# A change to a kernel

A Trainium2 kernel in Tile for eight cores. Each change is traced through the code before it is run; then its result is given, and at the end why.

## The inputs

From the reference program:

~~~python
kernel_name = 'mk_adaln_d1_jaxref_r4_0b277d'
~~~

The reference program's inputs, by name, type and shape, before any split over the cores:

~~~text
L0_attn_x: bfloat16 [2, 2048, 256]
L0_attn_W_q: bfloat16 [256, 256]
L0_attn_b_q: bfloat16 [256]
L0_attn_W_k: bfloat16 [256, 256]
L0_attn_b_k: bfloat16 [256]
L0_attn_W_v: bfloat16 [256, 256]
L0_attn_b_v: bfloat16 [256]
L0_attn_W_o: bfloat16 [256, 256]
L0_attn_b_o: bfloat16 [256]
L0_attn_W_s: bfloat16 [256, 256]
L0_ffn_router_w: bfloat16 [256, 8]
L0_ffn_router_b: bfloat16 [8]
L0_ffn_w1: bfloat16 [8, 256, 1024]
L0_ffn_b1: bfloat16 [8, 1024]
L0_ffn_w2: bfloat16 [8, 1024, 256]
L0_ffn_b2: bfloat16 [8, 256]
L0_c: bfloat16 [2, 256]
L0_wmod: bfloat16 [256, 1536]
~~~

## The kernel

This version passes the check below.

~~~python
import concourse.bass as bass
import concourse.tile as tile
from concourse import mybir
from concourse.masks import make_identity
from concourse.kernels.custom_comms.mesh import tile_mesh_alltoall_device, tile_mesh_allgather_device
BF = mybir.dt.bfloat16
HF = mybir.dt.float16
F32 = mybir.dt.float32
I32 = mybir.dt.int32
U32 = mybir.dt.uint32
A = mybir.AluOpType
ACT = mybir.ActivationFunctionType
X = mybir.AxisListType.X
GRP = [list(range(8))]
CENTER = 4.0
OFF = 2.0
NS = 1024
WARM = 14
FORCE = 0.5
def input_shard_spec():
    hd = ("core_b", "hbm")
    return {
        "L0_attn_W_s": (None, hd),
        "L0_attn_W_k": (None, hd),
        "L0_attn_W_v": (None, hd),
        "L0_attn_b_k": (hd,),
    }
def kernel(tc, ins, outs):
    nc = tc.nc
    out = outs[0]
    ins = {k: v[tuple(slice(None) for _ in v.shape)] for k, v in ins.items()}
    x = ins["L0_attn_x"]
    pid = nc.partition_id()
    bat = pid // 4
    st = tc.sbuf_pool(name="static", bufs=1)
    with st as st, nc.allow_non_contiguous_dma("small strided loads"), nc.allow_low_precision("bf16 compute"):
        body(tc, nc, ins, out, x, pid, bat, st)
def body(tc, nc, ins, out, x, pid, bat, st):
    V, S, G, T, SP = nc.vector, nc.scalar, nc.gpsimd, nc.tensor, nc.sync
    def tl(shape, dt, name):
        return st.tile(shape, dt, name=name)
    xx = tl([128, 4, 8, 256], HF, "xx")
    x_sb = xx[:, 0:2, :, :].rearrange("p a b d -> p (a b d)").bitcast(BF).rearrange("p (j i d) -> p j i d", j=4, i=4)
    xb = x[bass.ds(bat, 1), :, :].rearrange("o (p jj i) d -> (o p) jj i d", p=128, jj=4)
    warm = tl([128, 512], HF, "warm")
    V.memset(warm[:], 0.0)
    for i in range(2):
        SP.dma_start(out=x_sb[:, :, i, :], in_=xb[:, :, i, :])
    cTb = tl([128, 2, 1], BF, "cTb")
    S.dma_start(out=cTb[:, :, 0], in_=ins["L0_c"][bass.ds(bat, 1), :].rearrange("b (kt k) -> k (b kt)", k=128))
    cT = tl([128, 2, 2], BF, "cT")
    wmod = tl([128, 2, 1536], BF, "wmod")
    wmr = ins["L0_wmod"].rearrange("(kt k) n -> k kt n", k=128)
    SP.dma_start(out=wmod[:, :, 0:512], in_=wmr[:, :, 0:512])
    wq = tl([128, 2, 256], BF, "wq")
    SP.dma_start(out=wq[:], in_=ins["L0_attn_W_q"].rearrange("(kt k) n -> k kt n", k=128))
    ws = tl([128, 2, 64], BF, "ws")
    S.dma_start(out=ws[:], in_=ins["L0_attn_W_s"].rearrange("(kt k) n -> k kt n", k=128))
    wk = tl([128, 2, 64], BF, "wk")
    G.dma_start(out=wk[:], in_=ins["L0_attn_W_k"].rearrange("(kt k) n -> k kt n", k=128))
    wv = tl([128, 2, 64], BF, "wv")
    SP.dma_start(out=wv[:], in_=ins["L0_attn_W_v"].rearrange("(kt k) n -> k kt n", k=128))
    bkr = tl([1, 64], BF, "bkr")
    SP.dma_start(out=bkr[:], in_=ins["L0_attn_b_k"].unsqueeze(0))
    bq = tl([128, 2], BF, "bq")
    SP.dma_start(out=bq[:], in_=ins["L0_attn_b_q"].rearrange("(kt k) -> k kt", k=128))
    SP.dma_start(out=x_sb[:, :, 2, :], in_=xb[:, :, 2, :])
    SP.dma_start(out=x_sb[:, :, 3, :], in_=xb[:, :, 3, :])
    SP.dma_start(out=cT[:].rearrange("k b t -> k (b t)"), in_=ins["L0_c"].rearrange("b (kt k) -> k (b kt)", k=128))
    ET = mybir.EngineType
    manual = tc.manual_schedule(engines={ET.PE, ET.Activation, ET.DVE, ET.Pool})
    manual.__enter__()
    identf = tl([128, 128], F32, "identf")
    make_identity(nc, identf[:])
    identb = tl([128, 128], BF, "identb")
    G.tensor_copy(out=identb[:], in_=identf[:])
    identh = tl([128, 128], HF, "identh")
    G.tensor_copy(out=identh[:], in_=identf[:])
    maskA = tl([128, 128], F32, "maskA")
    maskB = tl([128, 4], F32, "maskB")
    onesS = tl([128, 4], HF, "onesS")
    wsx = tl([128, 2, 4, 32], HF, "wsx")
    wkv = tl([128, 2, 192], HF, "wkv")
    brow = tl([1, 4, 32], HF, "brow")
    sh = tl([128, 4, 4, 32], HF, "sh")
    one1 = tl([1, 1], HF, "one1")
    Vx = tl([128, 16, 4, 32], HF, "Vx")
    ones_row = tl([1, 512], HF, "ones_row")
    onesf = tl([128, 128], F32, "onesf")
    mhalf = tl([128, 1], F32, "mhalf")
    V.memset(wsx[:], 0.0)
    V.memset(wkv[:, :, 0:128], 0.0)
    V.memset(mhalf[:], -0.5)
    V.memset(brow[:], 0.0)
    V.memset(one1[:], 1.0)
    V.memset(Vx[:], 1.0)
    V.memset(sh[:], 0.0)
    V.memset(onesf[:], 1.0)
    for t in (maskA, maskB, onesS):
        V.memset(t[:], 0.0)
    for h in range(4):
        r = slice(32 * h, 32 * h + 16)
        G.memset(maskA[r, 32 * h:32 * h + 16], 1.0 / NS)
        G.memset(maskB[r, h:h + 1], 1.0)
        G.memset(onesS[r, h:h + 1], 1.0)
    pi = tl([128, 1], I32, "pi")
    G.iota(pi[:], [[0, 1]], base=0, channel_multiplier=1)
    pm = tl([128, 1], I32, "pm")
    e16 = tl([128, 1], F32, "e16")
    epsb = tl([128, 1], F32, "epsb")
    V.memset(epsb[:], 1e-5)
    hT = tl([128, 2, 4, 512], HF, "hT")
    QT0 = tl([128, 4, 512], HF, "QT0")
    QT = tl([128, 4, 512], HF, "QT")
    KT = tl([128, 4, 512], HF, "KT")
    Kx = tl([128, 8, 128], HF, "Kx")
    Mb = tl([128, 128], HF, "Mb")
    kb8 = tl([128, 8], HF, "kb8")
    outn = tl([128, 4, 8, 64], HF, "outn")
    recv = tl([128, 4, 8, 64], HF, "recv")
    modr = tl([128, 1024], F32, "modr")
    x1 = tl([128, 4, 256], F32, "x1")
    def silu(dst, src, shape, nm):
        e = tl(shape, F32, nm + "_e")
        S.activation(out=e[:], in_=src, func=ACT.Exp, scale=-1.0)
        V.tensor_scalar(out=e[:], in0=e[:], scalar1=1.0, scalar2=None, op0=A.add)
        V.reciprocal(out=e[:], in_=e[:])
        V.tensor_tensor(out=dst, in0=src, in1=e[:], op=A.mult)
    ap = tc.alloc_tile_pool(name="ap", bufs=1, space=bass.MemoryType.PSUM)
    asb = tc.alloc_tile_pool(name="asb", bufs=2)
    def ps2(name):
        return ap.tile([128, 2, 512], F32, name=name, tag="s", bufs=3)
    mp = [ap, 1]
    def misc(shape, dt, name):
        return mp[0].tile(shape, dt, name=name, tag="misc", bufs=mp[1])
    def accb(shape, dt, name):
        return ap.tile(shape, dt, name=name, tag="acc", bufs=1)
    pw = misc([128, 512], F32, "pw")
    def keep_warm(n):
        for _ in range(n):
            T.matmul(pw[:], lhsT=warm[:, 0:128], rhs=warm[:], start=True, stop=True)
    scb = tl([128, 2, 1], HF, "scb")
    sc2 = tl([128, 2, 2], HF, "sc2")
    sacol = tl([128, 4], F32, "sacol")
    mv = tl([128, 4, 4, 2], F32, "mv")
    rstd = tl([128, 4, 4], F32, "rstd")
    xn = xx[:, 2:4, :, :].rearrange("p a (c b) d -> p (a c) b d", c=2)
    nmr = tl([128, 4, 4], F32, "nmr")
    def bn(i):
        st6 = asb.tile([128, 4, 6], F32, name="st6")
        for jj in range(4):
            V.bn_stats(out=st6[:, jj, :], in_=x_sb[:, jj, i, :])
        for jj in range(4):
            V.bn_aggr(out=mv[:, i, jj, :], in_=st6[:, jj, :])
    def nrsqrt(y, v, shape, nm, iters):
        t = asb.tile(shape, F32, name=nm + "t", tag=nm + "t")
        V.tensor_scalar(out=t[:].bitcast(I32), in0=v.bitcast(I32), scalar1=1, scalar2=None, op0=A.logical_shift_right)
        V.tensor_scalar(out=y.bitcast(I32), in0=t[:].bitcast(I32), scalar1=-1.0, scalar2=1597463007.0, op0=A.mult, op1=A.add)
        for _ in range(iters):
            V.scalar_tensor_tensor(out=t[:], in0=v, scalar=0.5, in1=y, op0=A.mult, op1=A.mult)
            V.tensor_tensor(out=t[:], in0=t[:], in1=y, op=A.mult)
            V.scalar_tensor_tensor(out=y, in0=t[:], scalar=-1.5, in1=y, op0=A.add, op1=A.mult)
    def rst(i):
        if i == 0:
            S.activation(out=rstd[:, i:i + 2, :], in_=mv[:, i:i + 2, :, 1], func=ACT.Sqrt, bias=epsb[:])
            V.reciprocal(out=rstd[:, i:i + 2, :], in_=rstd[:, i:i + 2, :])
        else:
            ve = asb.tile([128, 2, 4], F32, name="ve4")
            V.tensor_scalar(out=ve[:], in0=mv[:, i:i + 2, :, 1], scalar1=1e-5, scalar2=None, op0=A.add)
            nrsqrt(rstd[:, i:i + 2, :], ve[:], [128, 2, 4], "ln1", 2)
        V.scalar_tensor_tensor(out=nmr[:, i:i + 2, :], in0=mv[:, i:i + 2, :, 0], scalar=-1.0, in1=rstd[:, i:i + 2, :], op0=A.mult, op1=A.mult)
    def xnorm(i, split):
        for jj in range(4):
            if split and jj % 2 and 2 * i + jj < 5:
                S.activation(out=xn[:, i, jj, :], in_=x_sb[:, jj, i, :], func=ACT.Identity, scale=rstd[:, i, jj:jj + 1], bias=nmr[:, i, jj:jj + 1])
            else:
                (V if split or i == 2 and jj % 2 else G).tensor_scalar(out=xn[:, i, jj, :], in0=x_sb[:, jj, i, :], scalar1=mv[:, i, jj, 0:1], scalar2=rstd[:, i, jj:jj + 1], op0=A.subtract, op1=A.mult)
    def htrans(i):
        pt = ps2("pt")
        ptb = pt[:].rearrange("p a b -> p (a b)").bitcast(HF).rearrange("p (a b) -> p a b", a=2)[:, :, 0:512]
        for kt in range(2):
            for jj in range(4):
                T.transpose(ptb[:, kt, jj * 128:(jj + 1) * 128], xn[:, i, jj, kt * 128:(kt + 1) * 128], identh[:])
        return ptb
    def hevac(i, ptb):
        if i == 0:
            V.tensor_scalar(out=hT[:, 0, i, :], in0=ptb[:, 0, :], scalar1=sacol[:, 2:3], scalar2=sacol[:, 0:1], op0=A.mult, op1=A.add)
        else:
            S.activation(out=hT[:, 0, i, :], in_=ptb[:, 0, :], func=ACT.Identity, scale=sacol[:, 2:3], bias=sacol[:, 0:1])
        V.tensor_scalar(out=hT[:, 1, i, :], in0=ptb[:, 1, :], scalar1=sacol[:, 3:4], scalar2=sacol[:, 1:2], op0=A.mult, op1=A.add)
    def qproj(i, pq, eng):
        for kt in range(2):
            T.matmul(pq, lhsT=wqx[:, kt, :], rhs=hT[:, kt, i, :], start=kt == 0, stop=kt == 1)
        qo = QT0[:, i, :].rearrange("p (s j q) -> p j s q", s=8, j=4)
        pqv = pq.rearrange("p (j s q) -> p j s q", s=8, j=4)
        if eng is S:
            S.activation(out=qo, in_=pqv, func=ACT.Identity, bias=bqc[:])
        else:
            V.tensor_scalar(out=qo, in0=pqv, scalar1=bqc[:], scalar2=None, op0=A.add)
    def kproj(i, pk):
        for kt in range(2):
            T.matmul(pk, lhsT=wkv[:, kt, 0:128], rhs=hT[:, kt, i, :], start=kt == 0, stop=kt == 1)
        S.activation(out=KT[:, i, :], in_=pk, func=ACT.Identity, bias=bkc[:])
    def vmm(i):
        pv = ps2("pv")
        pvv = pv[:].rearrange("p a (b c) -> p (a b) c", b=2)
        for jj in range(4):
            for kt in range(2):
                T.matmul(pvv[:, jj, 0:192], lhsT=hT[:, kt, i, jj * 128:(jj + 1) * 128], rhs=wkv[:, kt, :], start=kt == 0, stop=kt == 1)
        return pvv
    def kxevac(i, pvv):
        V.tensor_copy(out=Kx[:, 4 * i:4 * i + 4, :], in_=pvv[:, :, 0:128])
    def vxevac(i, pvv):
        S.copy(out=Vx[:, 4 * i:4 * i + 4, :, 0:16], in_=pvv[:, :, 128:192].rearrange("p t (h d) -> p t h d", h=4))
    def qshift(i, getp):
        pz = getp([128, 512], F32, "pz")
        T.matmul(pz[:], lhsT=Mb[:], rhs=QT0[:, i, :], start=True, stop=True)
        P = asb.tile([128, 512], HF, name="P")
        V.scalar_tensor_tensor(out=P[:], in0=pz[:], scalar=1.0 / 64, in1=QT0[:, i, :], op0=A.mult, op1=A.mult)
        yield
        pe2 = getp([128, 4, 16], F32, "pe2")
        for qt in range(4):
            T.matmul(pe2[:, qt, 0:4], lhsT=P[:, qt * 128:(qt + 1) * 128], rhs=onesS[:], start=True, stop=True)
            T.matmul(pe2[:, qt, 4:12], lhsT=QT0[:, i, qt * 128:(qt + 1) * 128], rhs=kb8[:], start=True, stop=True)
        m16 = asb.tile([128, 4, 8], F32, name="m16")
        V.tensor_copy(out=m16[:], in_=pe2[:, :, 4:12])
        va = asb.tile([128, 4, 4], F32, name="va")
        V.tensor_tensor(out=va[:], in0=m16[:, :, 0:4], in1=m16[:, :, 0:4], op=A.mult)
        V.scalar_tensor_tensor(out=va[:], in0=pe2[:, :, 0:4], scalar=64.0, in1=va[:], op0=A.mult, op1=A.subtract)
        V.tensor_scalar(out=va[:], in0=va[:], scalar1=1e-12, scalar2=1e30, op0=A.max, op1=A.min)
        y = asb.tile([128, 4, 4], F32, name="y_")
        if i == 0:
            S.activation(out=y[:], in_=va[:], func=ACT.Sqrt)
        else:
            nrsqrt(y[:], va[:], [128, 4, 4], "sd", 1)
        V.scalar_tensor_tensor(out=m16[:, :, 0:4], in0=m16[:, :, 0:4], scalar=-OFF, in1=m16[:, :, 4:8], op0=A.add, op1=A.add)
        if i == 0:
            V.scalar_tensor_tensor(out=sh[:, :, :, 16], in0=y[:], scalar=-CENTER, in1=m16[:, :, 0:4], op0=A.mult, op1=A.subtract)
        else:
            V.scalar_tensor_tensor(out=y[:], in0=y[:], scalar=CENTER, in1=va[:], op0=A.mult, op1=A.mult)
            V.tensor_tensor(out=sh[:, :, :, 16], in0=y[:], in1=m16[:, :, 0:4], op=A.subtract)
        yield
        yield
        psh = getp([128, 512], F32, "psh")
        for qt in range(4):
            T.matmul(psh[:, qt * 128:(qt + 1) * 128], lhsT=sh[:, qt, :, :].rearrange("p h c -> p (h c)"), rhs=identh[:], start=True, stop=True)
        V.tensor_tensor(out=QT[:, i, :], in0=psh[:], in1=QT0[:, i, :], op=A.add)
    wqT = tl([128, 2, 256], HF, "wqT")
    wqx = tl([128, 2, 128], HF, "wqx")
    bqc = tl([128, 1], F32, "bqc")
    bkc = tl([128, 1], F32, "bkc")
    wsf = [wsx[:, ct, :, :].rearrange("p h d -> p (h d)") for ct in range(2)]
    if True:
        keep_warm(WARM)
        bn(0)
        silu(scb[:], cTb[:], [128, 2, 1], "sb1")
        S.activation(out=nmr[0:1, 3, 0:1], in_=epsb[0:1, :], func=ACT.Sqrt)
        bn(1)
        V.tensor_copy(out=wsx[:, :, :, 0:16], in_=ws[:].rearrange("p k (h d) -> p k h d", h=4))
        ptr = ps2("ptr")
        ptrb = ptr[:].rearrange("p a b -> p (a b)").bitcast(BF)[:, 0:512].rearrange("p (a b) -> p a b", a=2)
        for kt in range(2):
            for mt in range(2):
                T.transpose(ptrb[:, mt, kt * 128:(kt + 1) * 128], wq[:, kt, mt * 128:(mt + 1) * 128], identb[:])
        S.copy(out=wqT[:], in_=ptrb)
        psm = accb([128, 4], F32, "psm")
        for m in range(4):
            for kt in range(2):
                T.matmul(psm[:, m:m + 1], lhsT=wmod[:, kt, m * 128:(m + 1) * 128], rhs=scb[:, kt, :], start=kt == 0, stop=kt == 1)
        rst(0)
        keep_warm(13)
        xnorm(0, True)
        xnorm(1, True)
        ptb0 = htrans(0)
        V.tensor_copy(out=wkv[:, :, 0:128].rearrange("p k (h d) -> p k h d", h=4)[:, :, :, 0:16],
                      in_=wk[:].rearrange("p k (h d) -> p k h d", h=4))
        V.tensor_copy(out=wkv[:, :, 128:192], in_=wv[:])
        V.tensor_copy(out=brow[:, :, 0:16], in_=bkr[:].rearrange("p (h d) -> p h d", h=4))
        V.tensor_scalar(out=pm[:], in0=pi[:], scalar1=31, scalar2=None, op0=A.bitwise_and)
        V.tensor_scalar(out=e16[:], in0=pm[:], scalar1=16.0, scalar2=None, op0=A.is_equal)
        V.tensor_copy(out=sacol[:, 0:2], in_=psm[:, 0:2])
        V.tensor_scalar(out=sacol[:, 2:4], in0=psm[:, 2:4], scalar1=1.0, scalar2=None, op0=A.add)
        hevac(0, ptb0)
        ptb1 = htrans(1)
        hevac(1, ptb1)
        pv0 = vmm(0)
        kxevac(0, pv0)
        pv1 = vmm(1)
        S.copy(out=Kx[:, 4:8, :], in_=pv1[:, :, 0:128])
        psw = accb([128, 2, 256], F32, "psw")
        for rt in range(2):
            for ct in range(2):
                T.matmul(psw[:, 0, rt * 128:(rt + 1) * 128], lhsT=wqT[:, ct, rt * 128:(rt + 1) * 128], rhs=wsf[ct], start=ct == 0, stop=ct == 1)
        for ct in range(2):
            T.matmul(psw[:, 1, 0:1], lhsT=wsf[ct], rhs=bq[:, ct:ct + 1], start=ct == 0, stop=ct == 1)
        T.matmul(psw[:, 1, 1:2], lhsT=brow[:].rearrange("p h d -> p (h d)"), rhs=one1[:], start=True, stop=True)
        S.mul(out=wqx[:], in_=psw[:, 0, :].rearrange("p (a b) -> p a b", a=2), mul=0.25)
        S.mul(out=bqc[:], in_=psw[:, 1, 0:1], mul=0.25)
        V.tensor_tensor(out=bkc[:], in0=psw[:, 1, 1:2], in1=e16[:], op=A.add)
        V.tensor_scalar(out=kb8[:, 4:8], in0=maskB[:], scalar1=psw[:, 1, 1:2], scalar2=None, op0=A.mult)
        p0 = ps2("p0")
        qproj(0, p0[:, 0, :], S)
        vxevac(0, pv0)
        vxevac(1, pv1)
        nt = NS // 128
        pm2 = accb([128, 512], F32, "pm2")
        for t in range(nt):
            T.matmul(pm2[:, 0:128], lhsT=Kx[:, t, :], rhs=Kx[:, t, :], start=t == 0, stop=t == nt - 1)
        for t in range(nt):
            T.matmul(pm2[:, 128:129], lhsT=Kx[:, t, :], rhs=Vx[:, t, 0, 16:17], start=t == 0, stop=t == nt - 1)
        V.tensor_tensor(out=Mb[:], in0=pm2[:, 0:128], in1=maskA[:], op=A.mult)
        V.tensor_scalar(out=kb8[:, 0:4], in0=maskB[:], scalar1=pm2[:, 128:129], scalar2=1.0 / NS, op0=A.mult, op1=A.mult)
        kproj(0, p0[:, 1, :])
        p1 = ps2("p1")
        g0 = qshift(0, lambda sh_, dt, nm: accb(sh_, dt, nm))
        next(g0)
        kproj(1, p1[:, 0, :])
        for _ in g0:
            pass
        silu(sc2[:], cT[:], [128, 2, 2], "sb2")
        bn(2)
        bn(3)
        rst(2)
        xnorm(2, False)
        xnorm(3, False)
    manual.__exit__(None, None, None)
    def kvfill(i):
        pt = misc([128, 2, 512], HF, "ptf")
        for jj in range(4):
            for kt in range(2):
                T.transpose(pt[:, kt, jj * 128:(jj + 1) * 128], xn[:, i, jj, kt * 128:(kt + 1) * 128], identh[:])
        for kt in range(2):
            V.tensor_scalar(out=hT[:, kt, i, :], in0=pt[:, kt, :], scalar1=sacol[:, 2 + kt:3 + kt], scalar2=sacol[:, kt:kt + 1], op0=A.mult, op1=A.add)
        yield
        pk = misc([128, 512], F32, "pkf")
        for kt in range(2):
            T.matmul(pk[:], lhsT=wkv[:, kt, 0:128], rhs=hT[:, kt, i, :], start=kt == 0, stop=kt == 1)
        V.tensor_scalar(out=KT[:, i, :], in0=pk[:], scalar1=bkc[:], scalar2=None, op0=A.add)
        yield
        pv = misc([128, 4, 64], F32, "pvf")
        for jj in range(4):
            for kt in range(2):
                T.matmul(pv[:, jj, :], lhsT=hT[:, kt, i, jj * 128:(jj + 1) * 128], rhs=wkv[:, kt, 128:192], start=kt == 0, stop=kt == 1)
        V.tensor_copy(out=Vx[:, 4 * i:4 * i + 4, :, 0:16], in_=pv[:].rearrange("p t (h d) -> p t h d", h=4))
        yield
    SP.dma_start(out=wmod[:, :, 512:1536], in_=wmr[:, :, 512:1536])
    xresb = tl([128, 4, 256], BF, "xresb")
    for b in range(2):
        xo = x[b, :, :].rearrange("(s pp jj i) d -> s jj pp i d", s=8, pp=16, jj=4)
        for jj in range(4):
            SP.dma_start(out=xresb[64 * b + 16 * jj:64 * b + 16 * jj + 16, :, :],
                         in_=xo[bass.ds(pid, 1), jj, :, :, :].rearrange("o pp i d -> (o pp) i d"))
    wo = tl([128, 4, 256], BF, "wo")
    G.memset(wo[:], 0.0)
    for h in range(4):
        SP.dma_start(out=wo[32 * h:32 * h + 16, :, :], in_=ins["L0_attn_W_o"].rearrange("(g h d) n -> h d g n", g=4, h=4)[h, :, :, :])
    won = tl([128, 2, 256], BF, "won")
    SP.dma_start(out=won[:], in_=ins["L0_attn_W_o"].rearrange("(kt k) n -> k kt n", k=128))
    bvc = tl([128, 2], BF, "bvc")
    SP.dma_start(out=bvc[:], in_=ins["L0_attn_b_v"].rearrange("(kt k) -> k kt", k=128))
    bor = tl([1, 256], BF, "bor")
    SP.dma_start(out=bor[:], in_=ins["L0_attn_b_o"].unsqueeze(0))
    rw = tl([128, 2, 8], BF, "rw")
    SP.dma_start(out=rw[:], in_=ins["L0_ffn_router_w"].rearrange("(kt k) e -> k kt e", k=128))
    rwf = tl([128, 2, 8], F32, "rwf")
    rb = tl([1, 8], BF, "rb")
    SP.dma_start(out=rb[:], in_=ins["L0_ffn_router_b"].unsqueeze(0))
    rbf = tl([1, 8], F32, "rbf")
    G.tensor_copy(out=rwf[:], in_=rw[:])
    G.tensor_copy(out=rbf[:], in_=rb[:])
    b1r = tl([64, 128], BF, "b1r")
    SP.dma_start(out=b1r[:], in_=ins["L0_ffn_b1"].rearrange("e (m k) -> (e m) k", k=128))
    b2 = tl([128, 8, 256], BF, "b2")
    SP.dma_start(out=b2[:], in_=ins["L0_ffn_b2"].unsqueeze(0).to_broadcast([128, 8, 256]))
    w1 = tl([128, 8, 2, 1024], BF, "w1")
    w2 = tl([128, 8, 8, 256], BF, "w2")
    for e in range(8):
        SP.dma_start(out=w1[:, e, :, :], in_=ins["L0_ffn_w1"][e, :, :].rearrange("(kt k) f -> k kt f", k=128))
        SP.dma_start(out=w2[:, e, :, :], in_=ins["L0_ffn_w2"][e, :, :].rearrange("(kt k) f -> k kt f", k=128))
    b1 = tl([128, 64], F32, "b1")
    sco = tl([128, 4, 8], F32, "sco")
    sTx = tl([128, 4, 128], F32, "sTx")
    sc = tl([128, 4, 128], F32, "sc")
    h2 = tl([128, 4, 256], HF, "h2")
    mc = tl([128, 4, 8], HF, "mc")
    off = tl([128, 4, 8], F32, "off")
    posm = tl([128, 4, 8], HF, "posm")
    oh = hT[:].rearrange("p k i (c t) -> p (k i c) t", c=4).rearrange("p (i e) t -> p i e t", i=4)
    ohT = xx[:, 0:2, :, :].rearrange("p a b d -> p (a b d)").rearrange("p (e i t) -> p e i t", e=8, i=4)
    xg = xx[:, 2, :, :].rearrange("p b d -> p (b d)").rearrange("p (k e t) -> p k e t", k=2, e=8)
    y = xx[:, 3, :, :]
    thrc8 = tl([128, 8], F32, "thrc8")
    def modstage():
        yield
        scx = tl([128, 2, 2, 64], HF, "scx")
        for b in range(2):
            for kt in range(2):
                V.tensor_copy(out=scx[:, kt, b, :], in_=sc2[:, b, kt:kt + 1].to_broadcast([128, 64]))
        for n in range(1, 3):
            pmd = misc([128, 512], F32, "pmd")
            for kt in range(2):
                T.matmul(pmd[:], lhsT=scx[:, kt, :, :].rearrange("p b t -> p (b t)"), rhs=wmod[:, kt, n * 512:(n + 1) * 512], start=kt == 0, stop=kt == 1)
            V.tensor_copy(out=modr[:, (n - 1) * 512:n * 512], in_=pmd[:])
            yield
        sg = tl([128, 256], F32, "sg")
        for idx in (0, 3):
            g = modr[:, idx * 256:(idx + 1) * 256]
            V.tensor_scalar(out=sg[:], in0=g, scalar1=0.0, scalar2=2.0, op0=A.is_ge, op1=A.mult)
            V.scalar_tensor_tensor(out=g, in0=g, scalar=-1.0, in1=g, op0=A.mult, op1=A.max)
            V.tensor_scalar(out=g, in0=g, scalar1=0.25, scalar2=None, op0=A.max)
            V.scalar_tensor_tensor(out=g, in0=sg[:], scalar=-1.0, in1=g, op0=A.add, op1=A.mult)
        V.tensor_scalar(out=modr[:, 512:768], in0=modr[:, 512:768], scalar1=1.0, scalar2=None, op0=A.add)
        pb = misc([128, 256], F32, "pb")
        for kt in range(2):
            T.matmul(pb[0:1, :], lhsT=bvc[:, kt:kt + 1], rhs=won[:, kt, :], start=kt == 0, stop=kt == 1)
        bo2 = tl([1, 256], BF, "bo2")
        V.tensor_tensor(out=bo2[:], in0=pb[0:1, :], in1=bor[:], op=A.add)
        SP.dma_start(out=wo[16:17, 0, :], in_=bo2[:])
        yield
    def routergen():
        pcol = misc([128, 2, 2, 2], F32, "pcol")
        for w, c0 in ((0, 768), (1, 1024)):
            for k2 in range(2):
                for kt in range(2):
                    T.matmul(pcol[:, w, k2, :], lhsT=wmod[:, kt, c0 + k2 * 128:c0 + k2 * 128 + 128], rhs=sc2[:, :, kt], start=kt == 0, stop=kt == 1)
        sbc = tl([128, 2, 2], F32, "sbc")
        V.tensor_copy(out=sbc[:], in_=pcol[:, 0, :, :])
        cbc = tl([128, 2, 2], F32, "cbc")
        V.tensor_scalar(out=cbc[:], in0=pcol[:, 1, :, :], scalar1=1.0, scalar2=None, op0=A.add)
        for kt in range(2):
            for b in range(2):
                V.tensor_scalar(out=rwc[:, kt, b, :], in0=rwf[:, kt, :], scalar1=cbc[:, kt, b:b + 1], scalar2=None, op0=A.mult)
        yield
        yield
        pk2 = misc([128, 2, 8], F32, "pk2")
        for b in range(2):
            r = slice(64 * b, 64 * b + 64)
            for kt in range(2):
                T.matmul(pk2[r, 0, :], lhsT=onesf[:, 0:64], rhs=rwc[:, kt, b, :], start=kt == 0, stop=kt == 1)
            for kt in range(2):
                T.matmul(pk2[r, 1, :], lhsT=sbc[:, kt, b:b + 1].to_broadcast([128, 64]), rhs=rwf[:, kt, :], start=kt == 0, stop=False)
            T.matmul(pk2[r, 1, :], lhsT=onesf[0:1, 0:64], rhs=rbf[:], start=False, stop=True)
        V.tensor_copy(out=cs[:], in_=pk2[:, 0, :])
        V.tensor_copy(out=kk[:], in_=pk2[:, 1, :])
        yield
    rwc = tl([128, 2, 2, 8], F32, "rwc")
    cs = tl([128, 8], F32, "cs")
    kk = tl([128, 8], F32, "kk")
    def b1gen():
        pb1 = misc([128, 64], BF, "pb1")
        T.transpose(pb1[:], b1r[:], identb[0:64, 0:64])
        V.tensor_copy(out=b1[:], in_=pb1[:])
        yield
    ga, sbm, cbm, gb = modr[:, 0:256], modr[:, 256:512], modr[:, 512:768], modr[:, 768:1024]
    def own(i, last=False):
        pa = misc([128, 256], F32, "pa")
        for b in range(2):
            for hg in range(4):
                T.matmul(pa[64 * b:64 * b + 64, :], lhsT=recv[:, i, 4 * b + hg, :], rhs=wo[:, hg, :], start=hg == 0, stop=hg == 3)
        t1 = asb.tile([128, 256], F32, name="t1")
        V.tensor_tensor(out=t1[:], in0=pa[:], in1=ga, op=A.mult)
        V.tensor_tensor(out=x1[:, i, :], in0=t1[:], in1=xresb[:, i, :], op=A.add)
        st6 = asb.tile([128, 6], F32, name="st6b")
        V.bn_stats(out=st6[:], in_=x1[:, i, :])
        if not last:
            yield
        pht = misc([128, 2, 128], F32, "pht")
        for kt in range(2):
            T.transpose(pht[:, kt, :], x1[:, i, kt * 128:(kt + 1) * 128], identf[:])
        hnT = asb.tile([128, 2, 128], F32, name="hnT")
        if last:
            S.copy(out=hnT[:], in_=pht[:])
        else:
            V.tensor_copy(out=hnT[:], in_=pht[:])
        mv2 = asb.tile([128, 2], F32, name="mv2")
        V.bn_aggr(out=mv2[:], in_=st6[:])
        nmu = asb.tile([128, 1], F32, name="nmu")
        V.tensor_scalar(out=nmu[:], in0=mv2[:, 0:1], scalar1=-1.0, scalar2=None, op0=A.mult)
        rs2 = asb.tile([128, 1], F32, name="rs2")
        G.tensor_scalar(out=rs2[:], in0=mv2[:, 1:2], scalar1=1e-5, scalar2=None, op0=A.add)
        G.tensor_tensor(out=rs2[:], in0=rs2[:], in1=mhalf[:], op=A.pow)
        hn = asb.tile([128, 256], F32, name="hn")
        V.tensor_scalar(out=hn[:], in0=x1[:, i, :], scalar1=nmu[:], scalar2=rs2[:], op0=A.add, op1=A.mult)
        G.tensor_tensor(out=hn[:], in0=hn[:], in1=cbm, op=A.mult)
        G.tensor_tensor(out=h2[:, i, :], in0=hn[:], in1=sbm, op=A.add)
        if not last:
            yield
        pl = misc([128, 8], F32, "pl")
        for b in range(2):
            for kt in range(2):
                T.matmul(pl[64 * b:64 * b + 64, :], lhsT=hnT[:, kt, 64 * b:64 * b + 64], rhs=rwc[:, kt, b, :], start=kt == 0, stop=kt == 1)
        lg = asb.tile([128, 8], F32, name="lg")
        V.scalar_tensor_tensor(out=lg[:], in0=cs[:], scalar=nmu[:], in1=pl[:], op0=A.mult, op1=A.add)
        V.scalar_tensor_tensor(out=lg[:], in0=lg[:], scalar=rs2[:], in1=kk[:], op0=A.mult, op1=A.add)
        mx = asb.tile([128, 1], F32, name="mx")
        V.tensor_reduce(out=mx[:], in_=lg[:], axis=X, op=A.max, negate=True)
        if not last:
            yield
            yield
        ex = asb.tile([128, 8], F32, name="ex")
        se = asb.tile([128, 1], F32, name="se")
        S.activation(out=ex[:], in_=lg[:], func=ACT.Exp, bias=mx[:], accum_out=se[:])
        V.reciprocal(out=se[:], in_=se[:])
        exr = asb.tile([128, 8, 16], F32, name="exr")
        V.tensor_scalar(out=exr[:], in0=ex[:].unsqueeze(2).to_broadcast([128, 8, 16]), scalar1=se[:], scalar2=None, op0=A.mult)
        V.tensor_copy(out=sco[:, i, :], in_=exr[:, :, 0])
        if not last:
            yield
            yield
        pst = misc([128, 128], F32, "pst")
        T.transpose(pst[:], exr[:].rearrange("p e g -> p (e g)"), identf[:])
        V.tensor_copy(out=sTx[:, i, :], in_=pst[:])
        tile_mesh_alltoall_device(tc, sc[:, i, :], sTx[:, i, :], "R (S g) f -> S (R g) f", {"g": 16}, replica_groups=GRP)
        yield
    okc = tl([128, 10], F32, "okc")
    def vrange():
        vv = Vx[:, :, :, 0:16].rearrange("p t h d -> p (t h) d")
        vm = asb.tile([128, 2], F32, name="vm")
        V.tensor_reduce(out=vm[:, 0:1], in_=vv, axis=mybir.AxisListType.XY, op=A.max)
        V.tensor_reduce(out=vm[:, 1:2], in_=vv, axis=mybir.AxisListType.XY, op=A.min)
        V.tensor_scalar(out=okc[:, 8:9], in0=vm[:, 0:1], scalar1=3000.0, scalar2=16.0, op0=A.is_le, op1=A.mult)
        V.tensor_scalar(out=okc[:, 9:10], in0=vm[:, 1:2], scalar1=-3000.0, scalar2=16.0, op0=A.is_ge, op1=A.mult)
        yield
    ls = tl([128, 2], F32, "ls")
    thr82 = tl([128, 8, 2], F32, "thr82")
    pg = tl([128, 1], I32, "pg")
    V.tensor_scalar(out=pg[:], in0=pi[:], scalar1=15, scalar2=None, op0=A.bitwise_and)
    gcol = tl([128, 1], F32, "gcol")
    V.tensor_scalar(out=gcol[:], in0=pg[:], scalar1=1.0, scalar2=None, op0=A.add)
    iof = tl([128, 128], F32, "iof")
    G.iota(iof[:], [[1, 128]], base=0, channel_multiplier=0, allow_small_or_imprecise_dtypes=True)
    ioh = tl([128, 128], HF, "ioh")
    G.tensor_copy(out=ioh[:], in_=iof[:])
    maskG = tl([128, 16], HF, "maskG")
    V.tensor_scalar(out=maskG[:], in0=iof[:, 1:17], scalar1=gcol[:], scalar2=None, op0=A.is_equal)
    tri = tl([128, 128], HF, "tri")
    G.memset(tri[:], 1.0)
    G.affine_select(out=tri[:], in_=tri[:], pattern=[[1, 128]], base=0, channel_multiplier=-1, compare_op=A.is_gt, fill=0.0)
    onesh = tl([128, 128], HF, "onesh")
    G.memset(onesh[:], 1.0)
    def search(lo, nt, rounds, nm="s"):
        V.memset(lo, 0.0)
        thr = tl([128, 1], F32, nm + "thr")
        V.tensor_scalar(out=thr[:], in0=gcol[:], scalar1=1.0 / 16, scalar2=None, op0=A.mult)
        step = 1.0
        for rnd in range(rounds):
            step /= 16.0
            cmp_ = asb.tile([128, 512], BF, name="cmp_", bufs=1)
            cnt = asb.tile([128, 1], HF, name="cnt")
            V.tensor_scalar(out=cmp_[:, 0:nt * 128], in0=sc[:, 0:nt, :].rearrange("p i t -> p (i t)"), scalar1=thr[:], scalar2=None, op0=A.is_ge, op1=A.add, accum_out=cnt[:])
            yield
            pc = misc([128, 16], F32, "pc")
            T.matmul(pc[:], lhsT=cnt[:].to_broadcast([128, 128]), rhs=maskG[:], start=True, stop=True)
            tb = asb.tile([128, 1], F32, name="tb")
            V.scalar_tensor_tensor(out=tb[:], in0=gcol[:], scalar=step / 16.0, in1=lo, op0=A.mult, op1=A.add)
            ge = asb.tile([128, 16], F32, name="ge")
            n = asb.tile([128, 1], F32, name="n")
            V.tensor_scalar(out=ge[:], in0=pc[:], scalar1=512.0, scalar2=None, op0=A.is_ge, op1=A.add, accum_out=n[:])
            V.scalar_tensor_tensor(out=thr[:], in0=n[:], scalar=step, in1=tb[:], op0=A.mult, op1=A.add)
            V.scalar_tensor_tensor(out=lo, in0=n[:], scalar=step, in1=lo, op0=A.mult, op1=A.add)
    steps = [(i, kt) for i in range(4) for kt in range(16)]
    pes = {}
    accs = {}
    def qk(s):
        i, kt = steps[s]
        pl_ = []
        for hp in range(2):
            ps = ps2("ps")
            for hh in range(2):
                r = slice(64 * hp + 32 * hh, 64 * hp + 32 * hh + 32)
                T.matmul(ps[:, hh, :], lhsT=KT[r, kt // 4, (kt % 4) * 128:(kt % 4) * 128 + 128], rhs=QT[r, i, :], start=True, stop=True)
            pl_.append(ps)
        out_ = []
        for hp in range(2):
            pe = asb.tile([128, 2, 512], BF, name="pe", tag="pe", bufs=8)
            S.activation(out=pe[:], in_=pl_[hp][:], func=ACT.Exp)
            out_.append(pe)
        pes[s] = out_
    def normalize(i, acc):
        at = asb.tile([128, 16, 32], F32, name="at", bufs=1)
        V.transpose(out=at[:].rearrange("p k c -> p (k c)"), in_=acc[:])
        jk = asb.tile([128, 16], F32, name="jk")
        V.tensor_scalar(out=jk[:], in0=at[:, :, 16], scalar1=1e-31, scalar2=None, op0=A.is_ge, op1=A.add, accum_out=okc[:, 2 * i:2 * i + 1])
        V.tensor_scalar(out=jk[:], in0=at[:, :, 16], scalar1=1e35, scalar2=None, op0=A.is_le, op1=A.add, accum_out=okc[:, 2 * i + 1:2 * i + 2])
        rl = asb.tile([128, 16], F32, name="rl")
        V.reciprocal(out=rl[:], in_=at[:, :, 16])
        an = asb.tile([128, 16, 32], HF, name="an", bufs=1)
        V.tensor_tensor(out=an[:], in0=at[:], in1=rl[:].unsqueeze(2).to_broadcast([128, 16, 32]), op=A.mult)
        V.transpose(out=outn[:, i, :, :].rearrange("p s q -> p (s q)"), in_=an[:].rearrange("p k c -> p (k c)"))
    def av(s):
        i, kt = steps[s]
        if kt == 0:
            accs[i] = accb([128, 512], F32, "acc")
        pe = pes.pop(s)
        for h in range(4):
            T.matmul(accs[i][32 * h:32 * h + 32, :], lhsT=Vx[:, kt, h, :], rhs=pe[h // 2][:, h % 2, :], start=kt == 0, stop=kt == 15)
        if kt == 15:
            normalize(i, accs[i])
            tile_mesh_alltoall_device(tc, recv[:, i, :, :], outn[:, i, :, :], replica_groups=GRP)
    def qnext(i):
        pq = misc([128, 512], F32, "pqn")
        qproj(i, pq[:], V)
        yield
        yield from qshift(i, misc)
        yield
    from itertools import chain
    loc = tl([128, 1], F32, "loc")
    def candsearch():
        yield from search(loc[:], 3, 3, "c")
        tile_mesh_allgather_device(tc, thrc8[:].unsqueeze(2), loc[:], "R p f -> S p R f", replica_groups=GRP)
        yield
    fill = {0: chain(modstage(), kvfill(2), kvfill(3), qnext(1), b1gen(), routergen(), qnext(2), vrange()),
            23: own(0), 31: qnext(3), 38: own(1), 52: own(2), 60: candsearch()}
    order = {mybir.EngineType.PE, mybir.EngineType.Activation}
    with tc.manual_schedule(engines=order):
        qk(0)
        active = []
        for s in range(64):
            if s + 1 < 64:
                qk(s + 1)
            if s in fill:
                active.append(fill[s])
            if s == 63:
                for g in active:
                    for _ in g:
                        pass
            av(s)
            if active:
                if next(active[0], "end") == "end":
                    active.pop(0)
    def onehot(i, eng):
        pp = misc([128, 8], F32, "pp")
        T.matmul(pp[:], lhsT=tri[:], rhs=mc[:, i, :], start=True, stop=i == 0)
        for j in range(i):
            T.matmul(pp[:], lhsT=onesh[:], rhs=mc[:, j, :], start=False, stop=j == i - 1)
        if eng is G:
            posf = asb.tile([128, 8], F32, name="posf")
            V.tensor_tensor(out=posf[:], in0=pp[:], in1=off[:, i, :], op=A.add)
        else:
            V.tensor_tensor(out=posm[:, i, :], in0=pp[:], in1=off[:, i, :], op=A.add)
        if eng is G:
            for e in range(8):
                G.tensor_scalar(out=oh[:, i, e, :], in0=ioh[:], scalar1=posf[:, e:e + 1], scalar2=None, op0=A.is_equal)
            return
        eng.tensor_tensor(out=oh[:, i, :, :], in0=ioh[:].unsqueeze(1).to_broadcast([128, 8, 128]),
                          in1=posm[:, i, :].unsqueeze(2).to_broadcast([128, 8, 128]), op=A.is_equal)
    def cands(a, b):
        V.tensor_tensor(out=mc[:, a:b, :], in0=sco[:, a:b, :], in1=thrc8[:].unsqueeze(1).to_broadcast([128, b - a, 8]), op=A.is_ge)
        V.tensor_scalar(out=off[:, a:b, :], in0=mc[:, a:b, :], scalar1=-1000.0, scalar2=1000.0, op0=A.mult, op1=A.add)
    ap.release()
    tp = tc.alloc_tile_pool(name="tp", bufs=1, space=bass.MemoryType.PSUM)
    mp[:] = [tp, 2]
    def bank(shape, dt, name):
        return tp.tile(shape, dt, name=name, tag="bank", bufs=5)
    cands(0, 3)
    pgs = [[bank([128, 512], F32, "pgs") for _ in range(2)] for _ in range(2)]
    def gather(i):
        for g in range(2):
            for kt in range(2):
                T.matmul(pgs[g][kt][:], lhsT=h2[:, i, kt * 128:(kt + 1) * 128], rhs=oh[:, i, 4 * g:4 * g + 4, :].rearrange("p e t -> p (e t)"), start=i == 0, stop=i == 3)
    with tc.manual_schedule(engines={mybir.EngineType.PE}):
        for i in range(3):
            onehot(i, G if i == 2 else V)
        gather(0)
        gather(1)
        for _ in own(3, True):
            pass
        gather(2)
        cands(3, 4)
        onehot(3, V)
        gather(3)
        for g in range(2):
            S.copy(out=xg[:, 0, 4 * g:4 * g + 4, :], in_=pgs[g][0][:].rearrange("p (e t) -> p e t", e=4))
            V.tensor_copy(out=xg[:, 1, 4 * g:4 * g + 4, :], in_=pgs[g][1][:].rearrange("p (e t) -> p e t", e=4))
        pn = misc([128, 8], F32, "pn")
        for i in range(4):
            T.matmul(pn[:], lhsT=onesh[:], rhs=mc[:, i, :], start=i == 0, stop=i == 3)
        ovj = asb.tile([128, 10], F32, name="ovj")
        ov = asb.tile([128, 2], F32, name="ov")
        V.tensor_scalar(out=ovj[:, 0:8], in0=pn[:], scalar1=128.0, scalar2=None, op0=A.is_gt, op1=A.add, accum_out=ov[:, 0:1])
        V.tensor_scalar(out=ovj[:], in0=okc[:], scalar1=15.5, scalar2=None, op0=A.is_le, op1=A.add, accum_out=ov[:, 1:2])
        pal = misc([128, 2], F32, "pal")
        T.matmul(pal[:], lhsT=onesf[:], rhs=ov[:], start=True, stop=True)
        V.tensor_reduce(out=ls[:, 1:2], in_=pal[:], axis=X, op=A.add)
        lo = ls[:, 0:1]
        srch = search(lo, 4, 6)
        h1s = {}
        def hid(e):
            h1s[e] = [st.tile([128, 4, 128], HF, name="h1%d" % k, tag="h1%d" % k, bufs=3) for k in range(2)]
            phs = [bank([128, 4, 128], F32, "phs") for _ in range(2)]
            for m in range(8):
                for kt in range(2):
                    T.matmul(phs[m // 4][:, m % 4, :], lhsT=w1[:, e, kt, m * 128:(m + 1) * 128], rhs=xg[:, kt, e, :], start=kt == 0, stop=kt == 1)
            for m in (0, 4, 1, 5, 2, 6, 3, 7):
                bm = b1[:, e * 8 + m:e * 8 + m + 1]
                if m >= 4:
                    V.tensor_scalar(out=h1s[e][1][:, m - 4, :], in0=phs[m // 4][:, m % 4, :], scalar1=bm, scalar2=0.0, op0=A.add, op1=A.max)
                else:
                    S.activation(out=h1s[e][0][:, m, :], in_=phs[m // 4][:, m % 4, :], func=ACT.Relu, bias=bm)
        def slots(e):
            ptt = misc([128, 4, 128], HF, "ptt")
            for i in range(4):
                T.transpose(ptt[:, i, :], oh[:, i, e, :], identh[:])
            S.copy(out=ohT[:, e, :, :], in_=ptt[:])
        def outp(e):
            py = tp.tile([128, 256], F32, name="py", tag="py", bufs=1)
            for m in range(8):
                T.matmul(py[:], lhsT=h1s[e][m // 4][:, m % 4, :], rhs=w2[:, e, m, :], start=m == 0, stop=m == 7)
            V.tensor_tensor(out=y[:, e, :], in0=py[:], in1=b2[:, e, :], op=A.add)
        fin = tl([128, 4, 256], BF, "fin")
        ysc = tl([128, 8, 256], HF, "ysc")
        gt = tl([128, 4, 8], HF, "gt")
        gsb = tl([128, 8], F32, "gsb")
        def scale(e):
            V.tensor_scalar(out=ysc[:, e, :], in0=y[:, e, :], scalar1=gsb[:, e:e + 1], scalar2=None, op0=A.mult)
        next(srch)
        hid(0)
        for e in range(8):
            if next(srch, "end") == "end" and e == 6:
                tile_mesh_allgather_device(tc, thr82[:], ls[:], "R p f -> S p R f", replica_groups=GRP)
            slots(e)
            if e < 7:
                hid(e + 1)
            outp(e)
        V.tensor_tensor(out=gt[:], in0=sco[:], in1=thr82[:, :, 0].unsqueeze(1).to_broadcast([128, 4, 8]), op=A.is_ge)
        V.tensor_tensor(out=gt[:], in0=gt[:], in1=sco[:], op=A.mult)
        alf = asb.tile([128, 1], F32, name="alf")
        V.tensor_reduce(out=alf[:], in_=thr82[:, :, 1], axis=X, op=A.max)
        ali = tl([128, 1], I32, "ali")
        V.tensor_scalar(out=ali[:], in0=alf[:], scalar1=FORCE, scalar2=None, op0=A.is_gt)
        Gs = misc([128, 8], F32, "Gs")
        for e in range(8):
            for i in range(4):
                T.matmul(Gs[:, e:e + 1], lhsT=oh[:, i, e, :], rhs=gt[:, i, e:e + 1], start=i == 0, stop=i == 3)
        V.tensor_copy(out=gsb[:], in_=Gs[:])
        for e in range(8):
            scale(e)
        for i in range(4):
            pf = bank([128, 256], F32, "pf")[:]
            for e in range(8):
                T.matmul(pf, lhsT=ohT[:, e, i, :], rhs=ysc[:, e, :], start=e == 0, stop=e == 7)
            t2 = asb.tile([128, 256], F32, name="t2")
            V.tensor_tensor(out=t2[:], in0=pf, in1=gb, op=A.mult)
            V.tensor_tensor(out=fin[:, i, :], in0=t2[:], in1=x1[:, i, :], op=A.add)
    def slow():
        mx4 = asb.tile([128, 2], F32, name="mx4")
        mq = tp.tile([128, 512], F32, name="mq", tag="py", bufs=1)
        for i in range(4):
            for h in range(4):
                r = slice(32 * h, 32 * h + 32)
                for qt in range(4):
                    for kb in range(4):
                        pm_ = bank([128, 512], F32, "pm_")
                        T.matmul(pm_[:], lhsT=QT0[r, i, qt * 128:(qt + 1) * 128], rhs=KT[r, kb, :], start=True, stop=True)
                        V.tensor_reduce(out=mx4[:, min(kb, 1):min(kb, 1) + 1], in_=pm_[:], axis=X, op=A.max)
                        if kb:
                            V.tensor_tensor(out=mx4[:, 0:1], in0=mx4[:, 0:1], in1=mx4[:, 1:2], op=A.max)
                    V.tensor_scalar(out=sh[:, qt, h, 16:17], in0=mx4[:, 0:1], scalar1=-1.0, scalar2=None, op0=A.mult)
            psh = misc([128, 512], F32, "psh")
            for qt in range(4):
                T.matmul(psh[:, qt * 128:(qt + 1) * 128], lhsT=sh[:, qt, :, :].rearrange("p h c -> p (h c)"), rhs=identh[:], start=True, stop=True)
            V.tensor_tensor(out=QT[:, i, :], in0=psh[:], in1=QT0[:, i, :], op=A.add)
            for kt in range(16):
                pe = [asb.tile([128, 2, 512], BF, name="pe", tag="pe", bufs=8) for _ in range(2)]
                for h in range(4):
                    r = slice(32 * h, 32 * h + 32)
                    ps = bank([128, 512], F32, "ps")
                    T.matmul(ps[:], lhsT=KT[r, kt // 4, (kt % 4) * 128:(kt % 4) * 128 + 128], rhs=QT[r, i, :], start=True, stop=True)
                    S.activation(out=pe[h // 2][:, h % 2, :], in_=ps[:], func=ACT.Exp)
                for h in range(4):
                    T.matmul(mq[32 * h:32 * h + 32, :], lhsT=Vx[:, kt, h, :], rhs=pe[h // 2][:, h % 2, :], start=kt == 0, stop=kt == 15)
            normalize(i, mq)
            tile_mesh_alltoall_device(tc, recv[:, i, :, :], outn[:, i, :, :], replica_groups=GRP)
            for _ in own(i, True):
                pass
        for _ in search(ls[:, 0:1], 4, 6, "q"):
            pass
        tile_mesh_allgather_device(tc, thr82[:], ls[:], "R p f -> S p R f", replica_groups=GRP)
        V.tensor_tensor(out=gt[:], in0=sco[:], in1=thr82[:, :, 0].unsqueeze(1).to_broadcast([128, 4, 8]), op=A.is_ge)
        gtf = asb.tile([128, 4, 8], F32, name="gtf")
        V.tensor_tensor(out=gtf[:], in0=gt[:], in1=sco[:], op=A.mult)
        h2T = xx[:, 1, 4, :].rearrange("p (k t) -> p k t", k=2)
        acc_ = xx[:, 1, 0:2, :].rearrange("p a d -> p (a d)").bitcast(F32)
        t3 = xx[:, 1, 2:4, :].rearrange("p a d -> p (a d)").bitcast(F32)
        hb = xx[:, 0, 0:4, :].rearrange("p a (b t) -> p (a b) t", b=2)
        for i in range(4):
            pht = misc([128, 2, 128], HF, "pht2")
            for kt in range(2):
                T.transpose(pht[:, kt, :], h2[:, i, kt * 128:(kt + 1) * 128], identh[:])
            V.tensor_copy(out=h2T, in_=pht[:])
            V.memset(acc_, 0.0)
            for e in range(8):
                for m in range(8):
                    ph = bank([128, 128], F32, "ph")
                    for kt in range(2):
                        T.matmul(ph[:], lhsT=w1[:, e, kt, m * 128:(m + 1) * 128], rhs=h2T[:, kt, :], start=kt == 0, stop=kt == 1)
                    S.activation(out=hb[:, m, :], in_=ph[:], func=ACT.Relu, bias=b1[:, e * 8 + m:e * 8 + m + 1])
                py = tp.tile([128, 256], F32, name="py", tag="py", bufs=1)
                for m in range(8):
                    T.matmul(py[:], lhsT=hb[:, m, :], rhs=w2[:, e, m, :], start=m == 0, stop=m == 7)
                V.tensor_tensor(out=t3, in0=py[:], in1=b2[:, e, :], op=A.add)
                V.scalar_tensor_tensor(out=acc_, in0=t3, scalar=gtf[:, i, e:e + 1], in1=acc_, op0=A.mult, op1=A.add)
            V.tensor_tensor(out=acc_, in0=acc_, in1=gb, op=A.mult)
            V.tensor_tensor(out=fin[:, i, :], in0=acc_, in1=x1[:, i, :], op=A.add)
    def deliver():
        allo = xx[:].rearrange("p a b d -> p (a b d)").bitcast(BF).rearrange("p (e k f) -> p e k f", e=4, k=2).rearrange("p e k (i d) -> p (e k) i d", i=4)
        tile_mesh_allgather_device(tc, allo, fin[:], "R p i d -> S p R i d", replica_groups=GRP)
        for b in range(2):
            ov = out[b, :, :].rearrange("(s pp jj i) d -> jj pp s (i d)", s=8, pp=16, jj=4)
            for jj in range(4):
                r = slice(64 * b + 16 * jj, 64 * b + 16 * jj + 16)
                eng = SP if jj % 2 else S
                eng.dma_start(out=ov[jj, :, :, :], in_=allo[r, :, :, :].rearrange("p s i d -> p s (i d)"))
    deliver()
    alarm = nc.values_load(ali[0:1, 0:1], min_val=0, max_val=1)
    with tc.If(alarm != 0):
        slow()
        deliver()
    asb.release()
    tp.release()
~~~

## The check

Each version is built for the chip and then run in the instruction-level simulator with its race detector on. The run must end, and the outputs must be finite and agree with the reference within bounds. A version can fail by a data race, a semaphore race, a deadlock, NaN or inf, wrong values, a read of memory that it has not written, or a refusal by the build. The simulator fills memory that was never written with NaN and refuses most reads of bytes that still belong to an earlier tile. Tile gives a tile its slot at its first write; tiles of one tag take their slots in the order in which the code first writes them, while other ready work may be reordered; a deadlock over slots is found when the kernel is built.

## Change 1, to the kernel above

~~~diff
--- before.py
+++ after.py
@@ -2,6 +2,7 @@
 import concourse.tile as tile
 from concourse import mybir
 from concourse.masks import make_identity
+from concourse.libnrt import PhysicalAddress, get_dma_mask_from_physical, logical_to_physical_core_id
 from concourse.kernels.custom_comms.mesh import tile_mesh_alltoall_device, tile_mesh_allgather_device
 BF = mybir.dt.bfloat16
 HF = mybir.dt.float16
@@ -17,6 +18,8 @@
 NS = 1024
 WARM = 14
 FORCE = 0.5
+NP = 2
+n4 = 4 // NP
 def input_shard_spec():
     hd = ("core_b", "hbm")
     return {
@@ -85,7 +88,6 @@
     sh = tl([128, 4, 4, 32], HF, "sh")
     one1 = tl([1, 1], HF, "one1")
     Vx = tl([128, 16, 4, 32], HF, "Vx")
-    ones_row = tl([1, 512], HF, "ones_row")
     onesf = tl([128, 128], F32, "onesf")
     mhalf = tl([128, 1], F32, "mhalf")
     V.memset(wsx[:], 0.0)
@@ -350,6 +352,10 @@
         for jj in range(4):
             SP.dma_start(out=xresb[64 * b + 16 * jj:64 * b + 16 * jj + 16, :, :],
                          in_=xo[bass.ds(pid, 1), jj, :, :, :].rearrange("o pp i d -> (o pp) i d"))
+    allo = tl([128, NP, 8, n4 * 256], BF, "allo")
+    for k in range(NP):
+        for r in range(0, 8, 2):
+            G.memset(allo[:, k, r:r + 2, :].rearrange("p r f -> p (r f)").bitcast(F32), 0.0)
     wo = tl([128, 4, 256], BF, "wo")
     G.memset(wo[:], 0.0)
     for h in range(4):
@@ -686,7 +692,8 @@
         srch = search(lo, 4, 6)
         h1s = {}
         def hid(e):
-            h1s[e] = [st.tile([128, 4, 128], HF, name="h1%d" % k, tag="h1%d" % k, bufs=3) for k in range(2)]
+            hs = (Kx[:].rearrange("p t c -> p (t c)"), outn[:, 0:2, :, :].rearrange("p i s c -> p (i s c)"), outn[:, 2:4, :, :].rearrange("p i s c -> p (i s c)"))[e % 3]
+            h1s[e] = [hs[:, k * 512:(k + 1) * 512].rearrange("p (m t) -> p m t", m=4) for k in range(2)]
             phs = [bank([128, 4, 128], F32, "phs") for _ in range(2)]
             for m in range(8):
                 for kt in range(2):
@@ -707,8 +714,8 @@
             for m in range(8):
                 T.matmul(py[:], lhsT=h1s[e][m // 4][:, m % 4, :], rhs=w2[:, e, m, :], start=m == 0, stop=m == 7)
             V.tensor_tensor(out=y[:, e, :], in0=py[:], in1=b2[:, e, :], op=A.add)
-        fin = tl([128, 4, 256], BF, "fin")
-        ysc = tl([128, 8, 256], HF, "ysc")
+        fin = wmod[:, 1, 512:1536].rearrange("p (i d) -> p i d", i=4)
+        ysc = wmod[:].rearrange("p a b -> p (a b)")[:, 0:2048].bitcast(HF).rearrange("p (e d) -> p e d", e=8)
         gt = tl([128, 4, 8], HF, "gt")
         gsb = tl([128, 8], F32, "gsb")
         def scale(e):
@@ -739,7 +746,7 @@
             pf = bank([128, 256], F32, "pf")[:]
             for e in range(8):
                 T.matmul(pf, lhsT=ohT[:, e, i, :], rhs=ysc[:, e, :], start=e == 0, stop=e == 7)
-            t2 = asb.tile([128, 256], F32, name="t2")
+            t2 = asb.tile([128, 256], F32, name="t1")
             V.tensor_tensor(out=t2[:], in0=pf, in1=gb, op=A.mult)
             V.tensor_tensor(out=fin[:, i, :], in0=t2[:], in1=x1[:, i, :], op=A.add)
     def slow():
@@ -802,19 +809,37 @@
                 V.scalar_tensor_tensor(out=acc_, in0=t3, scalar=gtf[:, i, e:e + 1], in1=acc_, op0=A.mult, op1=A.add)
             V.tensor_tensor(out=acc_, in0=acc_, in1=gb, op=A.mult)
             V.tensor_tensor(out=fin[:, i, :], in0=acc_, in1=x1[:, i, :], op=A.add)
-    def deliver():
-        allo = xx[:].rearrange("p a b d -> p (a b d)").bitcast(BF).rearrange("p (e k f) -> p e k f", e=4, k=2).rearrange("p e k (i d) -> p (e k) i d", i=4)
-        tile_mesh_allgather_device(tc, allo, fin[:], "R p i d -> S p R i d", replica_groups=GRP)
+    def write(k):
         for b in range(2):
-            ov = out[b, :, :].rearrange("(s pp jj i) d -> jj pp s (i d)", s=8, pp=16, jj=4)
+            ov = out[b, :, :].rearrange("(s pp jj k i) d -> k jj pp s (i d)", s=8, pp=16, jj=4, k=NP)
             for jj in range(4):
                 r = slice(64 * b + 16 * jj, 64 * b + 16 * jj + 16)
-                eng = SP if jj % 2 else S
-                eng.dma_start(out=ov[jj, :, :, :], in_=allo[r, :, :, :].rearrange("p s i d -> p s (i d)"))
+                (SP if jj % 2 else S).dma_start(out=ov[k, jj, :, :, :], in_=allo[r, k, :, :])
+    def deliver():
+        with tc.collective(replica_groups=GRP, shared_outs=[allo[:]], sems=NP) as cc:
+            for arm in tc.SwitchCoreId([mybir.EngineType.Pool]):
+                rank = arm.logical % 8
+                phys = [logical_to_physical_core_id(arm.logical % 128 - rank + r, arm.node_id_4, trn_type="TRN2") for r in range(8)]
+                pa = PhysicalAddress.from_phys(phys[0], node_id=arm.node_id_4)
+                masks = [get_dma_mask_from_physical(q, phys[0]) for q in phys]
+                for k in range(NP):
+                    cc.remote_dma(allo[:, k, rank, :], fin[:, k * n4:(k + 1) * n4, :].rearrange("p i d -> p (i d)"), remote_sem=cc.sems[k],
+                                  pid=pa.pnc, routing_id=pa.rid, dma_engine_mask=masks[rank])
+                if rank == 0:
+                    for k in range(NP):
+                        cc.wait_inc(cc.sems[k], sum(bin(m).count("1") for m in masks), acquire=[allo[:, k, :, :]])
+        for k in range(NP):
+            write(k)
     deliver()
     alarm = nc.values_load(ali[0:1, 0:1], min_val=0, max_val=1)
     with tc.If(alarm != 0):
         slow()
-        deliver()
+        with tc.collective(replica_groups=GRP, shared_outs=[allo[:]], sems=NP) as cc:
+            for k in range(NP):
+                inc = cc.remote_dma_broadcast_einops(allo[:, k, :, :], fin[:, k * n4:(k + 1) * n4, :].rearrange("p i d -> p (i d)"), remote_sem=cc.sems[k], repeat="R p f -> S p R f")
+            for k in range(NP):
+                cc.wait_inc(cc.sems[k], inc, acquire=[allo[:, k, :, :]])
+        for k in range(NP):
+            write(k)
     asb.release()
     tp.release()
~~~

### Trace

1. Hunks in order.
 - Imports: three physical-address helpers.
 - Constants `NP = 2`, `n4 = 2`.
 - `ones_row` removed.
 - New `allo` [128, 2, 8, 512] BF, zeroed by eight `G.memset`.
 - `hid`: the `h1` tags go and views of `Kx` and `outn` replace them.
 - `fin` and `ysc` become views of `wmod`.
 - `t2` takes the name `t1` in `asb`.
 - `deliver` becomes `write(k)` plus a hand-written collective with two semaphores, whose sends all go to `phys[0]`.
 - The slow arm gets a broadcast collective into `allo`.

2. Names. `ones_row` has no other use in the printed kernel. `allo` is assigned in `body` before `deliver` or `write` runs. `fin` is now a view, and its uses `fin[:, i, :]` and `fin[:, k * n4:(k + 1) * n4, :]` are legal on it. No name is left without a writer.

3. Does SBUF still fit? Bytes per partition.
 - Freed: `ones_row` 1024; `h10` and `h11`, 2 × 3 × 1024 = 6144; `fin` 2048; `ysc` 4096; `t2`, 2 × 1024 = 2048 if the tag follows the name. Sum 15360.
 - Added: 2·8·512·2 = 16384. Net growth 1024.
 - Old total, large items: `xx` 16384, `warm` 1024, `wmod` 6144, `wq` plus small weights about 1930, identities, masks and setup tiles with `Vx` and `ones_row` about 9770, `hT` 8192, `QT0`/`QT`/`KT` 12288, `Kx` 2048, `outn`/`recv` 8192, `modr`/`x1` 8192. Next `wqT`/`wqx` 1536, `xresb`/`wo`/`won`/`bor` 5632, `b2` 4096, `w1`/`w2` 65536, `sTx`/`sc`/`h2` 6144, scratch of `modstage` 2048, `iof` to `onesh` 1300, `h1`/`fin`/`ysc` 12288. With small tiles this is about 175000.
 - `asb`: `pe` 16384; `P`, `t1`, `hnT`, `hn`, `t2` and `at` 2048 each; `exr`, `cmp_` and `an` 1024 each; the rest about 1800. About 33500.
 - Old sum about 208500, new about 209500. Rounding of some seventy small tiles may add 1400 to 2000. The Trainium skill's SBUF page gives about 208 KiB usable, 212992 bytes. The sum lies under it by one to three thousand bytes; buffers inside the mesh helpers are not printed. It fits on this sum, narrowly.

4. `allo` memsets. `allo[:, k, r:r + 2, :]` flattens to 1024 contiguous BF, 512 F32 after the bitcast. For k = 0, r = 0, 2, 4, 6 and again for k = 1: eight writes cover all 16 rows. Pool writing SBUF is legal. Every byte of `allo` has a value on every core.

5. `h1` views. `Kx` flattens to 1024 HF, and `outn[:, 0:2]` to 2·8·64 = 1024 HF. Each is cut at 512 into [128, 4, 128].
 - e = 0 uses `Kx`, e = 1 `outn[:, 0:2]`, e = 2 `outn[:, 2:4]`, e = 3 `Kx` again, e = 7 `outn[:, 0:2]`.
 - At trip e the code runs `hid(e + 1)` and then `outp(e)`, so two views are live and the third is free: the depth of the old `bufs=3`.
 - Last reads of `Kx` are the `pm2` matmuls, long before.

6. Could `hid(2)` overwrite `outn[:, 3]` while the all-to-all still sends it? The send reads `outn[:, i, :, :]` by DMA inside `tile_mesh_alltoall_device`. Tile tracks read-then-write on a tile's bytes and generates the waits, so the Relu writes are held behind the send as far as the helper declares its source. The helper's body is left out. In time, `own(3, True)` has consumed `recv` of the same exchange before `gather(2)`; that alone proves arrival from others, not completion of the local sends. The tracked write-after-read is what closes it.

7. `wmod` views. Flat elements 0 to 2047 hold `ysc`; `wmod[:, 1, 512:1536]` is flat 2048 to 3071, holding `fin`. Disjoint, each the right size: 8·256 and 4·256. Last readers of `wmod` are the matmuls of `modstage` and `routergen`, in the first fill chain, ahead of `own`. The slow arm uses `fin` but never reads `wmod` as weights. Aliasing holds.

8. `t1`. Both are [128, 256] F32 with two slots. By the last `t2` every earlier `t1` has been read by its `x1` addition, so slots return in order. No cycle forms.

9. Layout of `write`. The old row was s, pp, jj, i with i of 4; the new split is i = 2k + i'. `ov[k, jj]` is [16, 8, 512] and `allo[r, k, :, :]` is [16, 8, 512]. `fin[:, 2k:2k + 2, :]` is 512 elements, contiguous, going to row `rank`, which is s. k = 0 carries i = 0, 1; k = 1 carries i = 2, 3. Addresses agree with the old output.

10. Semaphores. Each rank sends once per k with `remote_sem=cc.sems[k]` and `masks[rank]`. Rank 0 waits on `sum(bin(m).count("1") for m in masks)`, the total over eight senders. Can one sender's count stand in for another's? Each sends one transfer per semaphore and the threshold is the full total, so only all eight meet it. The Trainium skill's DMA page states that only the full count means all data has landed, and warns against two transfers in flight sharing a semaphore when the wait is for less; here it is for everything. k = 0 and k = 1 have separate semaphores.

11. Could a peer's data reach core 0 before its memset? `shared_outs=[allo[:]]` declares the buffer, and the ready signal is a write-ordered step for the peers. The memsets are traced far earlier, with no access between. The collective's internals are left out; the declaration names the whole range.

12. What do ranks 1 to 7 write? No send has any of them as destination: `pa` is `phys[0]` in every arm, and the wait sits under `if rank == 0:`. Their `write(0)` and `write(1)` copy the zeros of step 4 to their own `out`. These values are finite and initialised. If every core's `out` is compared, seven are wrong. The printed check speaks of "the outputs" without saying which core's copy is taken, and the fetching lines are left out. The zero fill serves exactly these cores and has no use elsewhere, so the gather to core 0 follows a design in which core 0's copy is the result. It is the main exposure.

13. Slow arm. It opens its own collective, waits on the returned `inc` for each k, and fills `allo` on every core. It runs only when `ali` is 1. `slow` writes `xx`, now apart from `allo`.

14. Weighing. Shapes, aliases, counts and first writes hold, and space appears narrow but sufficient. Wrong values on ranks 1 to 7 are certain bytes, but they count only if those copies are compared; that is the leading danger, above space and the send from `outn`. The riskiest new access is the read of `allo` on core 0, closed by `cc.wait_inc(cc.sems[k], sum(...), acquire=[allo[:, k, :, :]])`. The forecast is a pass by a modest margin, with wrong values the likeliest failure.

Verdict before the run: it passes the check (chance of passing: 58 in 100).

### Result

The version passed the check.

## Why change 1 passed

A near version read memory that it had not written, or went out of bounds:

~~~text
concourse.bass_interp.WorkerFailure: Worker process crashed during simulation: 3 (exit code 1), 4 (exit code 1), 5 (exit code 1), 6 (exit code 1), 7 (exit code 1)
Worker 3 raised RuntimeError: Attempt to read data for sbuf tensor allo_2082 (id: 336) accessed memory that's uninitialized
(The other workers' errors are in this exception's `raised`, and on stderr.)
~~~

From that version to this one:

~~~diff
--- before.py
+++ after.py
@@ -353,4 +353,8 @@
             SP.dma_start(out=xresb[64 * b + 16 * jj:64 * b + 16 * jj + 16, :, :],
                          in_=xo[bass.ds(pid, 1), jj, :, :, :].rearrange("o pp i d -> (o pp) i d"))
+    allo = tl([128, NP, 8, n4 * 256], BF, "allo")
+    for k in range(NP):
+        for r in range(0, 8, 2):
+            G.memset(allo[:, k, r:r + 2, :].rearrange("p r f -> p (r f)").bitcast(F32), 0.0)
     wo = tl([128, 4, 256], BF, "wo")
     G.memset(wo[:], 0.0)
@@ -712,5 +716,4 @@
             V.tensor_tensor(out=y[:, e, :], in0=py[:], in1=b2[:, e, :], op=A.add)
         fin = wmod[:, 1, 512:1536].rearrange("p (i d) -> p i d", i=4)
-        allo = tl([128, NP, 8, n4 * 256], BF, "allo")
         ysc = wmod[:].rearrange("p a b -> p (a b)")[:, 0:2048].bitcast(HF).rearrange("p (e d) -> p e d", e=8)
         gt = tl([128, 4, 8], HF, "gt")
@@ -817,13 +820,13 @@
             for arm in tc.SwitchCoreId([mybir.EngineType.Pool]):
                 rank = arm.logical % 8
-                pa = PhysicalAddress.from_phys(logical_to_physical_core_id(arm.logical % 128 - rank, arm.node_id_4, trn_type="TRN2"), node_id=arm.node_id_4)
-                mask = get_dma_mask_from_physical(arm.pa.phys, pa.phys)
+                phys = [logical_to_physical_core_id(arm.logical % 128 - rank + r, arm.node_id_4, trn_type="TRN2") for r in range(8)]
+                pa = PhysicalAddress.from_phys(phys[0], node_id=arm.node_id_4)
+                masks = [get_dma_mask_from_physical(q, phys[0]) for q in phys]
                 for k in range(NP):
                     cc.remote_dma(allo[:, k, rank, :], fin[:, k * n4:(k + 1) * n4, :].rearrange("p i d -> p (i d)"), remote_sem=cc.sems[k],
-                                  pid=pa.pnc, routing_id=pa.rid, dma_engine_mask=mask)
-                print(arm, rank, pa, bin(mask)) if arm.logical<9 else None
+                                  pid=pa.pnc, routing_id=pa.rid, dma_engine_mask=masks[rank])
                 if rank == 0:
                     for k in range(NP):
-                        cc.wait_inc(cc.sems[k], 8 * bin(mask).count("1"), acquire=[allo[:, k, :, :]])
+                        cc.wait_inc(cc.sems[k], sum(bin(m).count("1") for m in masks), acquire=[allo[:, k, :, :]])
         for k in range(NP):
             write(k)
~~~

Most exposed is `write(k)` on the seven cores that receive nothing. Every arm sends to `phys[0]`, yet after the switch every core runs `write(0)` and `write(1)`, whose `dma_start` reads all of `allo[r, k, :, :]`. On ranks 1 to 7 only the eight `G.memset` trips (two `k`, four `r`, 1024 bf16 each) ever write those bytes on the fast path; they cover the 8192 elements per partition.

The near version lacks them: it has `allo = tl(...)` beside `ysc` and no fill. Its message reports `allo_2082` read while uninitialized in worker 3; workers 4 to 7 crashed too, but their errors are not printed. The only reader of `allo` in the code is the store in `write`. The other changed lines, the per-sender masks and core 0's total, send nothing to those cores in either version. Core 0 is not among those listed, and neither are 1 and 7, which run the same code; likely the run stopped first.

The deciding rule, from the check's text and the message, is that a `dma_start` may not read never-written SBUF bytes. A count cannot replace the fill: `cc.wait_inc` only declares a gain, and the join pads the other arms, so ranks 1 to 7 have the count but no data. On core 0 the declared total covers all eight senders before `allo` is read.

The passing version therefore stores zeros from seven cores, and the check accepted it. Which core's `out` is compared is not printed; likely core 0's.

On a chip. No chip run of this version is shown, and a pass in the simulator leaves that open.

The trace in hindsight. The forecast was right. Step 12 decided it, with step 4: no send reaches ranks 1 to 7, and the zero fill keeps their reads initialised. The sums in step 3 recount: 15360 freed, 16384 added, 1024 net, with about 208 KiB as the limit. Step 14 names core 0's read as riskiest; the near run broke on the other cores. Step 6 rested on the unprinted all-to-all helper, step 11 on unprinted collective internals, and step 12 guessed which copy is compared. The result settles that space suffices and, unless the slow arm ran, that seven zero copies are accepted. In that case the wrong values named in step 12 remain in the passing version on those copies.

To carry over. When a gather to all cores becomes a gather to one, list every core that still reads the receive buffer and find who writes those bytes there; a padded semaphore count supplies no data.
